# A change to a kernel

A Trainium2 kernel in raw Bass. Each change is traced through the code before it is run; then its result is given, and at the end why.

## The inputs

The reference program's inputs, by name, type and shape:

~~~text
x: float32 [1250, 768]
src: int32 [41250]
dst: int32 [41250]
L0_gnn_W: float32 [768, 768]
L0_gnn_b: float32 [768]
L1_gnn_W1: float32 [768, 1024]
L1_gnn_a_src1: float32 [4, 256]
L1_gnn_a_dst1: float32 [4, 256]
L1_gnn_b1: float32 [1024]
L1_gnn_g1: float32 [1024]
L1_gnn_be1: float32 [1024]
L1_gnn_Wr1: float32 [768, 1024]
L1_gnn_br1: float32 [1024]
L1_gnn_W2: float32 [1024, 768]
L1_gnn_a_src2: float32 [1, 768]
L1_gnn_a_dst2: float32 [1, 768]
L1_gnn_b2: float32 [768]
L1_gnn_g2: float32 [768]
L1_gnn_be2: float32 [768]
L1_gnn_Wr2: float32 [1024, 768]
L1_gnn_br2: float32 [768]
~~~

## The kernel

This version passes the check below. Parts that the changes do not touch are left out, as marked.

~~~python
from contextlib import ExitStack
import concourse.bass as bass
from concourse import mybir
P = 128
N = 1250
T = -(-N // P)
NP = T * P
LAST = N - (T - 1) * P
E = 41250
ET = -(-E // P)
D = 768
KD = D // P
H, HID = 4, 256
HC = H * HID
KH = HC // P
HS = HID + 2
XS = D + 2
WSCALE = 64.0
# ... lines 19 to 22 left out
WD = 16
NB = NP // WD
SUBS = P // WD
# ... lines 26 to 49 left out
C1 = 5
W1C = C1 * P
PSLOTS = 5
ESLOTS = 6
# ... lines 54 to 61 stand in the diff
EARLY = len(NORM_AT)
LAYER2 = ["tr2", "x0", "tr3", "x1", "x2", "tr4", "x3", "tr5", "x4", "tr6", "r0", "x5", "tr7", "r1", "tr8", "x6", "tr9", "x7", "x8", "x9"]
# ... lines 64 to 67 left out
HALVES = T // C1
E2SLOTS, F2SLOTS = 4, 2
AHEAD = 2
# ... lines 71 to 77 stand in the diff
    return banks_read(users[-1] // C1, users[-1] % C1 + 1) if users else 0
def banks_read(ch, n):
    return ch * 2 * C1 + n
# ... lines 81 to 83 left out
KB = 1024
def gnn_program(nc, x, src, dst, W0, b0, W1, a_src1, a_dst1, b1, g1, be1, Wr1, br1,
                W2, a_src2, a_dst2, b2, g2, be2, Wr2, br2, out):
    dt = mybir.dt
    f32, f16, bf16, i32, i16, u16 = dt.float32, dt.float16, dt.bfloat16, dt.int32, dt.int16, dt.uint16
# ... lines 89 to 91 left out
    with ExitStack() as ctx:
        def sem(name):
            return ctx.enter_context(nc.semaphore(name))
        ARENA = 207 * KB
        arena = ctx.enter_context(nc.sbuf_tensor("arena", [P, ARENA // 4], f32))
        psum = ctx.enter_context(nc.psum_tensor("psum", [P, 8 * 512], f32))
        def at(byte, shape, dtype, parts=P):
            n = 1
            for s in shape:
                n *= s
            size = n * bytes_of[dtype]
            assert byte % 4 == 0 and byte + size <= ARENA, (byte, shape)
            v = arena[0:parts, byte // 4:byte // 4 + -(-size // 4)]
            if dtype != f32:
                v = v.bitcast(dtype)
            v = v[:, 0:n]
            if len(shape) == 2:
                v = v.rearrange("p (a b) -> p a b", a=shape[0])
            elif len(shape) == 3:
                v = v.rearrange("p (a b c) -> p a b c", a=shape[0], b=shape[1])
            return v
        pos = 0
        def small(shape, dtype, parts=P):
            nonlocal pos
            v = at(pos, shape, dtype, parts)
            n = 1
            for s in shape:
                n *= s
            pos += -(-n * bytes_of[dtype] // 4) * 4
            return v
        ident = small([P], f32)
# ... lines 123 to 126 left out
        ones_h = small([2], f16)
        half = small([T], f32)
# ... lines 129 to 135 stand in the diff
        stats = small([2, 6], f32)
        mv = small([2], f32)
        veps = small([1], f32)
        rstd = small([1], f32)
# ... lines 140 to 150 left out
        uv = small([8, T], f32)
# ... lines 152 to 161 left out
        par_rows = at(4 * KB, [4, HC], f32)
        CT = at(20 * KB, [T, NP], u16)
        assert T * NP * 2 == 25 * KB
# ... lines 165 to 173 stand in the diff
        assert 4 * ETP + 4 * NB <= 16 * 10 * T + 8 * C1
        RING = G * (T * WD + P) * 2
        ring_key = [at(4 * KB + i * RING, [GP, T * WD, 2], f16) for i in range(KSLOTS)]
# ... lines 177 to 210 left out
        x1t_hi = at(95 * KB, [KD, NP], f16)
        x1t_lo = at(110 * KB, [KD, NP], f16)
# ... lines 213 to 216 left out
        xl = [xl_pairs[h // 2][:, h % 2] for h in range(H)]
        a_junk = at(180 * KB, [8, HID], bf16)
# ... lines 219 to 234 stand in the diff
        w2 = [w2_rows[:, k] for k in range(KH - 1)] + [w2_last]
        assert 45 * KB + (KH - 1) * W2_ROW <= 66 * KB + 64
# ... lines 237 to 271 left out
        p_deg, p_flag = bank(7, 2 * T), psum[0:1, 512 * 7 + 32:512 * 7 + 33]
        p_neg = [psum[:, 512 * i:512 * i + NP // 2].bitcast(f16) for i in (6, 0)]
# ... lines 274 to 279 stand in the diff
        p_row2 = [psum[:, 3072:3072 + W2C], psum[:, 0:W2C]]
# ... lines 281 to 287 stand in the diff
        uv_d = nc.dram_tensor("uv_scratch", [8 * NP], f32).ap()
# ... lines 289 to 303 stand in the diff
            ln2_var ln2_rstd r2_in0 r2_in1 r2_used out_ok out_dma
            par_b0 par_a1s par_a1d par_br1 par_b1 par_g1 par_be1 par_a2s par_a2d par_br2 par_b2 par_g2 par_be2
# ... lines 306 to 310 left out
            def steps_done(new=0):
                nonlocal here
                here += new
                return here + before
# ... lines 315 to 340 left out
        def _(sp):
# ... lines 342 to 348 left out
            def weights(i, ks=None):
                for k in ks if ks is not None else range(W_ROWS[i][1]):
                    q = W_FIRST[i] + k
                    slots = len(W_STAGE[i])
                    before = q - (slots if k >= slots else 6)
                    if before >= 0:
                        sp.wait_ge(S["w_hi"], before + 1)
                        sp.wait_ge(S["w_lo"], before + 1)
                    sp.dma_start(W_STAGE[i][k % slots], W_ROWS[i][0][k * P:(k + 1) * P, :]).then_inc(S[f"w_in{q % 6}"], 16)
# ... lines 358 to 382 left out
            for h in range(3):
                sp.dma_start(as_row[h], everywhere(as_d[h * NP:(h + 1) * NP])).then_inc(S[f"asr{h}"], 16)
            sp.wait_ge(S["w_lo"], W_FIRST[3])
            dot_row(0)
            dot_row(1)
            def rows(c, h):
                sp.wait_ge(S["uv_free"], c * H + h + 1)
# ... lines 390 to 397 stand in the diff
                    sp.wait_ge(S["uv_rows"], 1)
                    sp.dma_start(uv_d.rearrange("(r p) -> r p", p=P), rows_sb).then_inc(S["uv_dram"], 16)
# ... lines 400 to 417 stand in the diff
            residual(1)
# ... lines 419 to 423 left out
            sp.wait_ge(S["w2a_ok"], KH - 1)
            weights(3, [0])
            sp.wait_ge(S["w2a_ok"], KH)
            weights(3, [1])
            for name, row, slot in (("par_br2", br2, 3), ("par_be2", be2, 2)):
                sp.dma_start(par_rows[:, slot, 0:D], everywhere(row)).then_inc(S[name], 16)
            sp.dma_start(r_early, x1_d[0]).then_inc(S["xb_in0"], 16)
            rows(1, 1)
# ... lines 432 to 449 stand in the diff
                sp.wait_ge(S["r2_sb"], t + 1)
                sp.dma_start(r2_d[t], r_early if t < AHEAD_R else r2_st[t % 2]).then_inc(S[f"r2_out{t % 2}"], 16)
# ... lines 452 to 458 stand in the diff
            sp.wait_ge(S["neg_out"], 16)
            sp.wait_ge(S["xl2_done"], T)
            for t in range(T):
                sp.dma_start(neg2[t], neg_d[:, t * NP:(t + 1) * NP]).then_inc(S[f"x_in{t}"], 16)
# ... lines 463 to 476 left out
            for m in range(2):
                cols = slice(m * D // 2, (m + 1) * D // 2)
# ... lines 479 to 482 left out
        def _(pool):
# ... lines 484 to 492 left out
            pool.iota(t_io, [[1, EG * P]], base=0, **loose).then_inc(S["iotas"], 1)
            pool.memset(ident, 0.0).then_inc(S["ident_ok"], 1)
            pool.memset(ident_w, 0.0).then_inc(S["ident_ok"], 1)
            pool.wait_ge(S["ident_ok"], 2)
            for m, shift, width in ((ident, 0, P), (ident_w, SELF, SELF + T * WD)):
                pool.affine_select(out=m, in_=m, compare_op=ALU.not_equal, fill=1.0, base=shift,
                                   pattern=[[-1, width]], channel_multiplier=1).then_inc(S["ident_ok"], 1)
            pool.wait_ge(S["ident_ok"], 4)
            pool.tensor_scalar(less_h, ident_h, -1.0, None, ALU.mult).then_inc(S["iotas"], 1)
# ... lines 502 to 516 stand in the diff
            pool.wait_ge(S["dinv_ok"], 1)
            pool.tensor_tensor(dinv, deg, half, ALU.pow).then_inc(S["dinv_ok"], 1)
            pool.sem_inc(S["gcn_rstd"], 1)
            with pool.Fori(0, T) as t:
# ... lines 521 to 530 stand in the diff
            pool.wait_ge(S["w_lo"], W_FIRST[2])
            for pair in xl_pairs:
# ... lines 533 to 557 stand in the diff
                    pool.memset(xl2_hi[:, :, D:D + 2], 1.0).then_inc(S["xl2_ones"], 1)
            pool.wait_ge(S["h1_ok"], T)
            param("par_g2", g2, 1, D)
            param("par_b2", b2, 0, D)
            pool.sem_inc(S["ln2_rstd"], 1)
            def root(n, js):
                pool.wait_ge(S["ln2_var"], n + 1)
                pool.wait_ge(S["ln2_rstd"], n + 1)
                pool.tensor_tensor(rstd2[:, js], veps2[:, js], half[:, js], ALU.pow).then_inc(S["ln2_rstd"], 1)
# ... lines 567 to 573 left out
        def _(pe):
            pe.wait_ge(S["ident_ok"], 4)
            pe.wait_ge(S["keys_prep"], 2)
            for g in range(EG):
# ... lines 578 to 593 stand in the diff
                    pe.wait_ge(S["h_read"], t - 1)
                else:
                    pe.wait_ge(S["ident_ok"], 4)
# ... lines 597 to 612 left out
            def product(o, lhs, rhs, t, kn, width, ks=None, begun=False):
                for k in ks or range(kn):
                    for n, part in enumerate(lhs):
                        for m, w in enumerate(rhs[:2 - n]):
                            for a in range(0, width, 512):
                                b = min(a + 512, width)
                                ins = pe.matmul(o[:, a:b], part[:, k, ds(t * P, P)], w[:, k, a:b],
                                                start=(not begun and k == 0 and n == 0 and m == 0), stop=(k == kn - 1 and n == 1))
                return ins
            NODE_PARTS = {"hh": (xt_hi, w0_hi), "lh": (xt_lo, w0_hi), "hl": (xt_hi, w0_lo)}
            def node_parts(t, k, names, counted=False):
                for name in names:
                    part, w = NODE_PARTS[name]
# ... lines 626 to 657 left out
            def count_block(b, counted):
# ... lines 659 to 663 left out
                t, row = b // SUBS, b % SUBS * WD
# ... lines 665 to 707 left out
            for q in range(T * KD - HELD, T * KD):
# ... lines 709 to 715 stand in the diff
            with pe.Fori(0, T // 2) as i:
# ... lines 717 to 735 left out
            pe.sem_inc(S["x1t_lo_ok"], 2)
            pe.sem_inc(S["xl_read"], 2)
# ... lines 738 to 743 left out
            for what, t, *k in X1_ORDER:
# ... lines 745 to 757 left out
                elif what == "part":
                    if k[0] == 0:
                        if t == 0:
                            pe.wait_ge(S["gcn_read"], T + 2)
                            pe.wait_ge(S["w_lo"], W_FIRST[2])
                        pe.wait_ge(S["x1t_lo_ok"], t + 3)
                        pe.wait_ge(S["xl_read"], t + 1)
# ... lines 765 to 767 left out
                elif t >= 2:
                    pe.wait_ge(S["x1t_lo_ok"], t + 3)
# ... lines 770 to 792 stand in the diff
                for k in ks:
                    for n, part in enumerate((h1t_hi[t], h1t_lo[t])):
                        for m, w in enumerate(rhs[:2 - n]):
# ... lines 796 to 799 left out
            def xl2_tile(t):
                pe.wait_ge(S["h1t_lo_ok"], t + 1)
                product2(p_x[X2_SLOT[t]], t, W2_WIDE, range(KH), XS).then_inc(S["xl2_done"], 1)
# ... lines 803 to 809 stand in the diff
            def attend1(n):
                ch, k = n // T, n % T
                pe.wait_ge(S["pf_ok"], n + 1)
# ... lines 813 to 820 stand in the diff
            for n in range(H * T):
                attend1(n)
            for n in range(H * T):
# ... lines 824 to 854 left out
            for t in range(AHEAD_R, T):
# ... lines 856 to 861 left out
                elif t in UV2_AT:
                    half = UV2_AT.index(t)
# ... lines 864 to 891 left out
        def _(act):
            def cast(out_, in_, signal, scale=1.0):
                act.activation(out_, in_, ACT.Copy, scale=scale).then_inc(signal, 1)
            def weights(i, ks=None):
                for k in ks if ks is not None else range(W_ROWS[i][1]):
                    q = W_FIRST[i] + k
                    act.wait_ge(S[f"w_in{q % 6}"], 16 * (q // 6 + 1))
                    cast(W_PARTS[i][0][k], W_STAGE[i][k % len(W_STAGE[i])], S["w_hi"], WSCALE)
# ... lines 900 to 927 left out
            for t in range(T):
# ... lines 929 to 931 left out
                act.activation(hs_hi[:, t, :], h_sb[:, t, :], ACT.Copy, scale=dinv[:, t:t + 1]).then_inc(S["hs_hi_ok"], 1)
            act.wait_ge(S["hs_lo_ok"], T)
            weights(1)
            for what, t, *_ in X1_ORDER:
                if what == "tr":
                    act.wait_ge(S["x1_tr"], t + 1)
                    cast(x1t_hi[:, :, t * P:(t + 1) * P], p_tr[t % 2].rearrange("p (k n) -> p k n", k=KD), S["x1t_hi_ok"])
                elif what == "xl":
# ... lines 940 to 958 stand in the diff
                    first = ATT_BANKS[ch][a]
                    act.activation(ssum[:, a:b], p_att[:, first:first + b - a, HID:HID + 1].rearrange("p j n -> p (j n)"), ACT.Copy)
                for j in range(C1):
                    cast(att[ch // H * C1 + j][:, ch % H * HID:(ch % H + 1) * HID], p_att[:, ATT_BANKS[ch][j], 0:HID], S["att_read"])
            def scale(ch):
                act.wait_ge(S["rsum_ok"], ch + 1)
                act.wait_ge(S["att_read"], banks_read(ch, C1))
                for j in range(C1):
                    part = att[ch // H * C1 + j][:, ch % H * HID:(ch % H + 1) * HID]
                    act.activation(part, part, ACT.Copy, scale=rsum[:, j:j + 1]).then_inc(S["att_read"], 1)
            def exps(n):
                ch, k, s = n // T, n % T, n % ESLOTS
                if k == EVICT_AT and ch:
                    evict(ch - 1)
                if k == SCALE_AT and ch:
                    scale(ch - 1)
                act.wait_ge(S["larger_ok"], n + 1)
# ... lines 976 to 982 stand in the diff
                if n in W2_AT:
                    k = W2_AT.index(n)
                    act.wait_ge(S["p_free"], (H + 1 + (k > 2) + (k == KH - 1)) * T)
                    weights(3, [k])
                    if k == KH - 1:
                        act.wait_ge(S["w2a_split"], 2)
# ... lines 989 to 1017 stand in the diff
            act.wait_ge(S["as2_rows"], 1)
            cast(as2_row[:, 0:1024], p_as2[0], S["asr2"])
            cast(as2_row[:, 1024:NP], p_as2[1], S["asr2"])
            def shift_rows(half):
                act.wait_ge(S["uv2_rows"], half + 1)
                for part, row in enumerate((u2_row, v2_row)):
                    cast(row[:, half * W2C:(half + 1) * W2C], p_row2[part], S["uvr2"])
            def exps2(n):
                half, k = n // T, n % T
# ... lines 1027 to 1052 left out
        def _(dve):
            steps_done, enter_loop, leave_loop = step_count()
            def weights(i, ks=None):
                for k in ks if ks is not None else range(W_ROWS[i][1]):
                    q = W_FIRST[i] + k
                    dve.wait_ge(S[f"w_in{q % 6}"], 16 * (q // 6 + 1))
                    dve.wait_ge(S["w_hi"], q + 1)
                    dve.scalar_tensor_tensor(W_PARTS[i][1][k], W_STAGE[i][k % len(W_STAGE[i])], WSCALE, W_PARTS[i][0][k],
                                             ALU.mult, ALU.subtract).then_inc(S["w_lo"], 1)
# ... lines 1062 to 1064 left out
            dve.tensor_reduce(tmm[:, 0, :], dst_f, axis=AX.X, op=ALU.min).then_inc(S["keys_prep"], 1)
            dve.tensor_reduce(tmm[:, 1, :], dst_f, axis=AX.X, op=ALU.max).then_inc(S["keys_prep"], 1)
# ... lines 1067 to 1070 left out
            dve.scalar_tensor_tensor(key_f, hi_i, float(KS), dst_f, ALU.mult, ALU.add).then_inc(S["keys_prep"], 1)
            dve.tensor_copy(lo_f, lo_i).then_inc(S["keys_prep"], 1)
# ... lines 1073 to 1076 left out
            dve.wait_ge(S["iotas"], 1)
# ... lines 1078 to 1084 stand in the diff
            dve.scalar_tensor_tensor(r_b, p_min, thr[:, 1:2], r_a, ALU.is_lt, ALU.mult).then_inc(S["dve"], 1)
            dve.wait_ge(S["dve"], steps_done(1))
            dve.scalar_tensor_tensor(r_c, r_b, -RANGE_BIG, t_io, ALU.mult, ALU.add).then_inc(S["dve"], 1)
            dve.wait_ge(S["dve"], steps_done(1))
            dve.scalar_tensor_tensor(r_d, t_io, 1.0, r_b, ALU.add, ALU.mult).then_inc(S["dve"], 1)
# ... lines 1090 to 1094 left out
            dve.tensor_scalar(span[:, 0:1], span[:, 0:1], RANGE_BIG, None, ALU.add).then_inc(S["dve"], 1)
            dve.wait_ge(S["dve"], steps_done(1))
            dve.tensor_scalar(span[:, 1:2], span[:, 1:2], 1.0, None, ALU.max).then_inc(S["dve"], 1)
            dve.wait_ge(S["dve"], steps_done(1))
# ... lines 1099 to 1110 stand in the diff
            dve.tensor_tensor(groups, end_t, first_t, ALU.subtract).then_inc(S["dve"], 1)
            dve.wait_ge(S["dve"], steps_done(1))
            dve.tensor_scalar(groups, groups, float(G - 1), float(G_INVERSE), ALU.add, ALU.mult).then_inc(S["dve"], 1)
# ... lines 1114 to 1117 left out
            dve.tensor_scalar(g_latest, groups, float(-G), float(ETP), ALU.mult, ALU.add).then_inc(S["dve"], 1)
# ... lines 1119 to 1130 left out
            def xt_low(t):
                dve.wait_ge(S["xt_hi_ok"], t + 1)
                cols = slice(t * P, (t + 1) * P)
# ... lines 1134 to 1153 left out
            def low_counts(t):
                dve.wait_ge(S["blk_free"], (t + 1) * SUBS)
                cols = slice(t * P, (t + 1) * P)
                dve.tensor_tensor(c_lo[:, t], CT[:, :, cols], c_hi[:, :, cols], ALU.subtract).then_inc(S["clo_ok"], 1)
# ... lines 1158 to 1166 left out
                    dve.tensor_scalar(key_s[(t + 1) % 2], key_s[t % 2], float(-P), None, ALU.add).then_inc(S["key_shift"], 1)
# ... lines 1168 to 1173 left out
            dve.wait_ge(S["deg_done"], T)
            dve.tensor_copy(deg_hi, p_deg[:, 0:T]).then_inc(S["dve"], 1)
            dve.wait_ge(S["dve"], steps_done(1))
            dve.tensor_tensor(deg, p_deg[:, T:2 * T], deg_hi, ALU.add).then_inc(S["dinv_ok"], 1)
            dve.wait_ge(S["dinv_ok"], 1)
            dve.tensor_scalar(zz[:, 0, :], deg, float(F16_EXACT), None, ALU.is_gt).then_inc(S["dve"], 1)
# ... lines 1180 to 1186 stand in the diff
                dve.scalar_tensor_tensor(hs_lo[:, t, :], h_sb[:, t, :], dinv[:, t:t + 1], hs_hi[:, t, :],
                                         ALU.mult, ALU.subtract).then_inc(S["hs_lo_ok"], 1)
            def moments(y, width, signal):
# ... lines 1190 to 1193 left out
                dve.bn_aggr(mv, stats.rearrange("p a b -> p (a b)")).then_inc(S["dve"], 1)
# ... lines 1195 to 1218 left out
                dve.tensor_scalar(neg[:, t, :], p_neg[t % 2], 0.0, NEG_BIG, ALU.is_equal, ALU.mult).then_inc(S["neg_ok"], 1)
# ... lines 1220 to 1235 left out
            def xl_evict(t):
                for i, pair in enumerate(xl_pairs):
                    cols = slice(2 * i * HID, 2 * (i + 1) * HID)
# ... lines 1239 to 1241 left out
            for what, t, *_ in X1_ORDER:
# ... lines 1243 to 1246 left out
                elif what == "xl":
# ... lines 1248 to 1254 left out
                    weights(2, WR1_AT.get(t, ()))
            dve.wait_ge(S["dve"], steps_done())
            dve.tensor_scalar(asd, asd_w, 1 / WSCALE, None, ALU.mult).then_inc(S["as_ok"], 1)
# ... lines 1258 to 1265 stand in the diff
                dve.wait_ge(S[f"w2a_in{k % 2}"], 16 * (k // 2 + 1))
# ... lines 1267 to 1308 left out
            def xl2_low(t):
                p = p_x[X2_SLOT[t]]
                dve.wait_ge(S["xl2_hi_ok"], t + 1)
                dve.tensor_scalar(asd[:, 0:2, t:t + 1].rearrange("p j a -> p (j a)"), p[:, D:XS], 1 / WSCALE, None, ALU.mult).then_inc(S["dve"], 1)
                steps_done(1)
                dve.scalar_tensor_tensor(xl2_lo[:, t, 0:D], p[:, 0:D], 1 / WSCALE, xl2_hi[:, t, 0:D],
                                         ALU.mult, ALU.subtract).then_inc(S["xl2_lo_ok"], 1)
# ... lines 1316 to 1320 left out
            def larger(n):
                ch, k, s = n // T, n % T, n % ESLOTS
# ... lines 1323 to 1331 left out
            def make_weights(n):
                ch, k, s = n // T, n % T, n % ESLOTS
# ... lines 1334 to 1340 left out
                dve.scalar_tensor_tensor(pf[n % PSLOTS], ee[s], 1.0, CT[:, k, ds(ch // H * W1C, W1C)],
                                         ALU.min, ALU.mult).then_inc(S["pf_ok"], 1)
            def norm_start(t):
# ... lines 1344 to 1362 stand in the diff
            for n in range(H * T):
                if n in DOT_AT:
# ... lines 1365 to 1375 stand in the diff
                    norm_start(NORM_AT[n])
                make_weights(H * T + n)
                if n in NORM_AT:
                    norm_end(NORM_AT[n])
            def xb_sum(t):
                xb = r_early if t < AHEAD_R else xb_ld[t % 2]
                dve.wait_ge(S[f"xb_in{t % 2}"], 16 * (t // 2 + 1))
                dve.tensor_tensor(xb, xb, par_rows[:, 3, 0:D], ALU.add).then_inc(S["dve"], 1)
                dve.wait_ge(S["dve"], steps_done(1))
            def r2_evict(t):
                dve.wait_ge(S["r2_done"], t + 1)
                if t >= 2:
# ... lines 1388 to 1437 stand in the diff
            xb_sum(2)
            xl2_low(9)
# ... lines 1440 to 1462 left out
            for n in range(HALVES * T):
                half, k, e = n // T, n % T, ee1[n % E2SLOTS]
# ... lines 1465 to 1491 left out
            def finish(first, end, n, read):
# ... lines 1493 to 1537 left out
                for j in js:
                    for m in range(2 if end == T else 1):
                        cols = slice(m * D // 2, (m + 1) * D // 2) if end == T else slice(0, D)
# ... lines 1541 to 1565 left out
~~~

## The check

Each version is built for the chip and then run in the instruction-level simulator with its race detector on. The run must end, and the outputs must be finite and agree with the reference within bounds. A version can fail by a data race, a semaphore race, a deadlock, NaN or inf, wrong values, a read of memory that it has not written, or a refusal by the build. The simulator fills memory that was never written with NaN and refuses most reads of bytes that still belong to an earlier tile.

## Change 1, to the kernel above

~~~diff
--- before.py
+++ after.py
@@ -54,8 +54,10 @@
 LEAD = 2
 EVICT_AT, SUMS_AT, SCALE_AT = 4, 5, 8
 NORM_AT = {9: 0, 18: 1}
-TR_AT = {11: 0, 20: 1}
-H1_AT = {19: 0, 29: 1}
+Z_AT = {13: 0, 22: 1}
+TR_AT = {12: 0, 21: 1}
+RELU_AT = {20: 0, 29: 1}
+H1_AT = {22: 0, 31: 1}
 W2_AT = (21, 23, 25, 28, 31, 33, 35, 38)
 DOT_AT = {12: 4, 20: 5, 28: 6, 36: 7}
 EARLY_DOTS = KH - len(DOT_AT)
@@ -71,7 +73,8 @@
 PAIRS = 3
 LAST_CUT = D + 1 - 512
 R2_AFTER = {1: 5, 4: 6, 7: 7, 10: 8, 13: 9}
-ATT_BANKS = [[(ch * C1 + j) % 8 for j in range(C1)] for ch in range(H)]
+R1_CUTS = (0, 512, 1024, N)
+ATT_BANKS = [[(5 + ch * C1 + j) % 8 for j in range(C1)] for ch in range(H)]
 ATT_BANKS += [[(4 + ch * C1 + j) % 6 for j in range(C1)] for ch in range(H)]
 def bank_reader(ch, j):
     users = [c * C1 + i for c in range(ch) for i in range(C1) if ATT_BANKS[c][i] == ATT_BANKS[ch][j]]
@@ -129,7 +132,6 @@
         flag_i = small([1], i32)
         over = small([1], f32)
         ones_f = small([1], f32)
-        not_first = small([1], f32)
         deg = small([T], f32)
         deg_hi = small([T], f32)
         dinv = small([T], f32)
@@ -165,9 +167,10 @@
         assert 4 * ETP <= 16 * 10 * T and pos >= late_pos + 16 * 10 * T
         less_h = at(125 * KB, [P], f16)
         tmm = at(125 * KB + 256, [2, EG], f32)
-        ones_row = at(206 * KB + 768, [P], f16, 2)
-        br1_parts = at(154 * KB, [HC], f16, 2)
-        br1_less = at(184 * KB, [HC // 2], f32, 2)
+        par_lines = at(154 * KB, [P], f32, 3 * KH)
+        par_cols = at(206 * KB + 768, [3 * KH], f32)
+        ln_scale = at(206 * KB + 768 + 96, [T], f32)
+        ln_bias = at(206 * KB + 768 + 96 + 4 * T, [T], f32)
         lo_s = at(late_pos, [2 * ETP], i16)
         key_s = [at(204 * KB + 4 * ETP * i, [2 * ETP], i16) for i in range(2)]
         packed = at(late_pos + 4 * ETP, [NB], i32, 1)
@@ -219,16 +222,16 @@
         wr1_hi = at(126 * KB, [KD, HC], f16)
         wr1_lo = at(138 * KB, [KD, HC], f16)
         wstr1 = [at(150 * KB, [HC], f32), at(65 * KB + 256, [HC], f32)]
-        as_row = [at(b * KB, [NP], f32) for b in (156, 161, 180)]
+        as_row = [at(b * KB, [NP], f32) for b in (156, 161, 181)]
         junk = [at(166 * KB + 2560 * i, [NP], bf16) for i in range(2)]
-        r_st = [at(172 * KB, [HC], f32), at(176 * KB, [HC], f32)]
+        r_st = [at(171 * KB, [N], f32), at(176 * KB, [N], f32)]
         pf = [at(66 * KB + 64 + 2560 * i, [W1C], f32) for i in range(PSLOTS)]
         ee = [at(79 * KB + 2560 * i, [W1C], f32) for i in range(ESLOTS)]
         att = [at((b + 4 * j) * KB, [HC], f32) for b in (95, 126) for j in range(C1)]
-        r_ld = [at(115 * KB, [HC], f32), at(119 * KB, [HC], f32)]
+        r_ld = [at(115 * KB, [KH, P], f32), at(119 * KB, [KH, P], f32)]
         h1t_hi = [at((b + 2 * j) * KB, [KH, P], f16) for b in (146, 95) for j in range(C1)]
         h1t_lo = [at((b + 2 * j) * KB, [KH, P], f16) for b in (156, 105) for j in range(C1)]
-        uv_row = [[at(b * KB + 2560 * i, [W1C], f32) for i in range(2)] for b in (180, 166)]
+        uv_row = [[at(b * KB + 2560 * i, [W1C], f32) for i in range(2)] for b in (181, 166)]
         W2_ROW = 2 * 2 * XS
         w2_rows = at(45 * KB, [KH - 1, 2, XS], f16)
         w2_last = at(186 * KB, [2, XS], f16)
@@ -274,6 +277,8 @@
         p_out = [psum[:, 1024 * i:1024 * i + D] for i in range(2)]
         p_tr = [psum[:, 3072:3072 + D], psum[:, 0:D]]
         p_rows = bank(1, P, 80)
+        p_cols = psum[:, 512 + P:512 + P + 3 * KH]
+        p_r1 = [[psum[:, 512 * b:512 * b + 512] for b in banks] for banks in ((6, 7, 0), (2, 3, 4))]
         p_x = [psum[:, 1024 + 1024 * i:2048 + 1024 * i] for i in range(2)]
         p_att = psum.rearrange("p (b n) -> p b n", b=8)
         p_h = psum[:, 512 * 6:512 * 8]
@@ -281,7 +286,7 @@
         p_as2 = [psum[:, 3072:4096], psum[:, 0:NP - 1024]]
         p_att2 = [psum[:, 2048 * i:2048 * i + 2048].rearrange("p (j n) -> p j n", j=C2) for i in range(2)]
         x1_d = nc.dram_tensor("x1_scratch", [T, P, D], f32).ap()
-        r1_d = nc.dram_tensor("r1_scratch", [T, P, HC], f32).ap()
+        r1_d = nc.dram_tensor("r1_scratch", [KH, P, N], f32).ap()
         r2_d = nc.dram_tensor("r2_scratch", [T, P, D], f32).ap()
         neg_d = nc.dram_tensor("neg_scratch", [P, T * NP], bf16).ap()
         as_d = nc.dram_tensor("as_scratch", [8 * NP], f32).ap()
@@ -289,15 +294,15 @@
         def everywhere(row):
             return row.rearrange("(a n) -> a n", a=1).to_broadcast([P, row.shape[0]])
         S = {n: sem(n) for n in """
-            pads src_in dst_in iotas ident_ok keys_prep keys_tr tile_rows ranges_f ranges_t ranges_i key_shift
+            pads src_in dst_in iotas ident_ok keys_prep set_up ranges_f ranges_i key_shift
             keys_ready0 keys_ready1 keys_ready2 keys_ready3 keys_free0 keys_free1 keys_free2 keys_free3 blk_done blk_free
             x_in0 x_in1 x_in2 x_in3 x_in4 x_in5 x_in6 x_in7 x_in8 x_in9 x_tr xt_hi_ok xt_lo_ok h_done h_read hs_hi_ok hs_lo_ok
-            w_in0 w_in1 w_in2 w_in3 w_in4 w_in5 w_hi w_lo clo_ok deg_done dinv_ok over_ok flag_done flag_ok
+            w_in0 w_in1 w_in2 w_in3 w_in4 w_in5 w_hi w_lo clo_ok deg_done dinv_ok over_ok flag_done
             neg_tr neg_ok gcn_done gcn_read gcn_var gcn_rstd x1_ok x1_out
             x1_tr x1t_hi_ok x1t_lo_ok as_ok as_tr as_rows as_dram asr0 asr1 max_ok
             xl_done xl_read xl_ones r1_done r1_read br1_ok r1_out0 r1_out1 neg_out
             uv_free uv_ok uv_tr uv_rows uv_dram uvr0 uvr1 ex_ok larger_ok pf_ok p_free rsum_ok att_read
-            ln_var ln_rstd h1_ok h1_tr h1t_hi_ok h1t_lo_ok r_in0 r_in1
+            ln_var ln_rstd ln_ready h1_ok h1_tr relu_ok h1_sum h1t_hi_ok h1t_lo_ok r_in0 r_in1
             w2a_in0 w2a_in1 w2a_ok w2a_split w2x_ok as2_ok as2_rows asr2
             xl2_done xl2_hi_ok xl2_lo_ok xl2_ones r2_done r2_sb r2_out0 r2_out1 xb_in0 xb_in1
             uv2_ok uv2_rows uvr2 ex2_ok g2_ok pf2_ok ph2_ok pl2_ok att2_done att2_read
@@ -390,8 +395,8 @@
                 for part in range(2):
                     sp.dma_start(uv_row[h % 2][part],
                                  everywhere(uv_d[(part * H + h) * NP + c * W1C:(part * H + h) * NP + (c + 1) * W1C])).then_inc(S[f"uvr{h % 2}"], 16)
-            for t in range(T):
-                if t == T - 2:
+            for t in range(KH):
+                if t == KH - 2:
                     sp.wait_ge(S["uv_ok"], 1)
                     dot_row(2)
                     dot_row(3)
@@ -400,18 +405,18 @@
                     sp.wait_ge(S["uv_dram"], 16)
                     rows(0, 0)
                     rows(0, 1)
-                if t == T // 2:
+                if t == KH // 2:
                     sp.wait_ge(S["max_ok"], 1)
                     sp.dma_start(as_row[0], everywhere(as_d[3 * NP:4 * NP])).then_inc(S["asr0"], 16)
                 sp.wait_ge(S["r1_read"], t + 1)
                 sp.dma_start(r1_d[t], r_st[t % 2]).then_inc(S[f"r1_out{t % 2}"], 16)
-            sp.wait_ge(S["r1_out0"], 16 * (T // 2))
-            sp.wait_ge(S["r1_out1"], 16 * (T // 2))
-            sp.wait_ge(S["uv_ok"], 1)
+            sp.wait_ge(S["r1_out0"], 16 * (KH // 2))
+            sp.wait_ge(S["r1_out1"], 16 * (KH // 2))
             def residual(t):
                 if t >= 2:
-                    sp.wait_ge(S["h1_ok"], t - 1)
-                sp.dma_start(r_ld[t % 2], r1_d[t]).then_inc(S[f"r_in{t % 2}"], 16)
+                    sp.wait_ge(S["h1_sum"], t - 1)
+                nodes = min(P, N - t * P)
+                sp.dma_start(r_ld[t % 2][:, :, 0:nodes], r1_d[:, :, t * P:t * P + nodes].rearrange("c p n -> p c n")).then_inc(S[f"r_in{t % 2}"], 16)
             dot_row(4)
             dot_row(5)
             residual(0)
@@ -432,18 +437,18 @@
             rows(1, 2)
             weights(3, [2])
             rows(1, 3)
+            weights(3, range(3, KH))
             residual(2)
             residual(3)
-            weights(3, range(3, KH))
             sp.wait_ge(S["larger_ok"], 2 * H * T)
             weights(4, [0, 1])
             residual(4)
             weights(4, [2, 3])
             residual(5)
+            weights(4, [4, 5])
             residual(6)
-            weights(4, [4, 5])
+            weights(4, [6, 7])
             residual(7)
-            weights(4, [6, 7])
             residual(8)
             residual(9)
             def r2_store(t):
@@ -452,7 +457,7 @@
             r2_store(0)
             sp.wait_ge(S["r2_out0"], 16)
             sp.dma_start(r_early, x1_d[1]).then_inc(S["xb_in1"], 16)
-            sp.wait_ge(S["h1_tr"], T)
+            sp.wait_ge(S["h1t_lo_ok"], T - 1)
             for t in (2, 3):
                 sp.dma_start(xb_ld[t % 2], x1_d[t]).then_inc(S[f"xb_in{t % 2}"], 16)
             r2_store(1)
@@ -502,15 +507,12 @@
             pool.memset(ones_h, 1.0).then_inc(S["iotas"], 1)
             pool.memset(ones_f, 1.0).then_inc(S["iotas"], 1)
             pool.memset(x_sb[:, T - 1, :], 0.0).then_inc(S["pads"], 1)
-            pool.memset(ones_row, 1.0).then_inc(S["br1_ok"], 1)
-            pool.tensor_scalar(not_first, ident[:, 0:1], -1.0, None, ALU.add).then_inc(S["br1_ok"], 1)
             pool.memset(half, -0.5).then_inc(S["half_ok"], 1)
             def param(name, row, slot, n=HC):
                 pool.dma_start(par_rows[:, slot, 0:n], everywhere(row)).then_inc(S[name], 16)
             flat = "h c -> (h c)"
             pool.wait_ge(S["blk_done"], NB)
             param("par_b0", b0, 2, D)
-            param("par_br1", br1, 3)
             param("par_a1s", a_src1.rearrange(flat), 0)
             param("par_a1d", a_dst1.rearrange(flat), 1)
             pool.wait_ge(S["half_ok"], 1)
@@ -521,10 +523,6 @@
                 pool.wait_ge(S["gcn_var"], t + 1)
                 pool.wait_ge(S["gcn_rstd"], t + 1)
                 pool.tensor_tensor(rstd, veps, half[:, 0:1], ALU.pow).then_inc(S["gcn_rstd"], 1)
-            pool.wait_ge(S["par_br1"], 16)
-            pool.wait_ge(S["br1_ok"], 2)
-            pool.tensor_scalar(par_rows[0:2, 3, :], par_rows[0:2, 3, :], WSCALE, None, ALU.mult).then_inc(S["br1_ok"], 1)
-            pool.wait_ge(S["br1_ok"], 3)
             pool.wait_ge(S["x1_ok"], T)
             param("par_b1", b1, 2)
             pool.wait_ge(S["neg_tr"], T)
@@ -533,25 +531,16 @@
                 pool.memset(pair[:, :, :, HID:HID + 2], 1.0).then_inc(S["xl_ones"], 1)
             pool.wait_ge(S["x1_tr"], T)
             pool.wait_ge(S["x1_out"], 16 * T)
-            pool.tensor_copy(br1_parts, par_rows[0:2, 3, :]).then_inc(S["br1_ok"], 1)
-            pool.wait_ge(S["br1_ok"], 4)
-            for i in range(2):
-                cols = slice(i * HC // 2, (i + 1) * HC // 2)
-                pool.tensor_scalar(br1_less, br1_parts[:, cols], not_first[0:2], None, ALU.mult).then_inc(S["br1_ok"], 1)
-                pool.wait_ge(S["br1_ok"], 5 + 2 * i)
-                pool.tensor_tensor(br1_parts[:, cols], br1_less, par_rows[0:2, 3, cols], ALU.add).then_inc(S["br1_ok"], 1)
-                pool.wait_ge(S["br1_ok"], 6 + 2 * i)
+            for i, (name, row) in enumerate((("par_br1", br1), ("par_g1", g1), ("par_be1", be1))):
+                pool.dma_start(par_lines[i * KH:(i + 1) * KH], row.rearrange("(c p) -> c p", p=P)).then_inc(S[name], 16)
             param("par_a2s", a_src2.rearrange(flat), 3, D)
             pool.wait_ge(S["xl_read"], T + 2)
             param("par_a2d", a_dst2.rearrange(flat), 2, D)
-            pool.wait_ge(S["as_rows"], 1)
-            param("par_g1", g1, 1)
-            param("par_be1", be1, 0)
             pool.sem_inc(S["ln_rstd"], 1)
             for t in range(T):
                 pool.wait_ge(S["ln_var"], t + 1)
                 pool.wait_ge(S["ln_rstd"], t + 1)
-                pool.tensor_tensor(rstd, veps, half[:, 0:1], ALU.pow).then_inc(S["ln_rstd"], 1)
+                pool.tensor_tensor(ln_scale[:, t:t + 1], veps, half[:, 0:1], ALU.pow).then_inc(S["ln_rstd"], 1)
                 if t == EARLY:
                     pool.wait_ge(S["p_free"], 2 * H * T)
                     pool.wait_ge(S["w_lo"], W_FIRST[4])
@@ -578,16 +567,16 @@
                 for m, o in enumerate((p_min, p_max)):
                     last = pe.matmul(o[:, g * P:(g + 1) * P], tmm[:, m, g:g + 1].to_broadcast([P, NB]), ident,
                                      start=True, stop=True)
-            last.then_inc(S["tile_rows"], 1)
+            last.then_inc(S["set_up"], 1)
             pe.wait_ge(S["keys_prep"], 4)
             for g in range(EG):
                 pe.transpose(p_key[:, g * P:(g + 1) * P], key_f[:, g, :], ident)
                 last = pe.transpose(p_lo3[:, g * P:(g + 1) * P], lo_f[:, g, :], ident)
-            last.then_inc(S["keys_tr"], 1)
+            last.then_inc(S["set_up"], 1)
             pe.wait_ge(S["ranges_f"], 1)
             for c in range(2):
                 last = pe.matmul(p_rng[:, c * NB:(c + 1) * NB], span[:, c:c + 1], ident[0:NB, 0:NB], start=True, stop=True)
-            last.then_inc(S["ranges_t"], 1)
+            last.then_inc(S["set_up"], 1)
             def transposes(t):
                 pe.wait_ge(S[f"x_in{t}"], 16)
                 if t >= 2:
@@ -709,7 +698,7 @@
                 project_nodes(q // KD, q % KD)
             pe.wait_ge(S["over_ok"], 1)
             pe.matmul(p_flag, over, ones_f, start=True, stop=True).then_inc(S["flag_done"], 1)
-            pe.wait_ge(S["flag_ok"], 1)
+            pe.wait_ge(S["over_ok"], 2)
             big = pe.alloc_register("big_counts")
             pe.reg_load(big, flag_i[0:1, 0:1])
             pe.sem_inc(S["gcn_read"], 2)
@@ -770,23 +759,31 @@
                     pe.wait_ge(S["xl_read"], t + 1)
                     product(p_x[t % 2], (x1t_hi, x1t_lo), (w1_hi, w1_lo), t, KD, HC).then_inc(S["xl_done"], 1)
             pe.wait_ge(S["w_lo"], W_FIRST[3])
-            pe.wait_ge(S["br1_ok"], 8)
-            for t in range(T):
-                o = p_x[t % 2]
-                if t < 2:
-                    pe.wait_ge(S["xl_read"], T + 1 + t)
-                else:
-                    pe.wait_ge(S["r1_read"], t - 1)
-                for a in (0, 512):
-                    pe.matmul(o[:, a:a + 512], ones_row, br1_parts[:, a:a + 512], start=True, stop=False)
-                product(o, (x1t_hi, x1t_lo), (wr1_hi, wr1_lo), t, KD, HC, range(KD // 2), True)
-                if t == 0:
+            pe.wait_ge(S["neg_ok"], T)
+            pe.wait_ge(S["x1t_lo_ok"], T + 2)
+            def r1_rows(c, ks):
+                for k in ks:
+                    for w, part in ((wr1_hi, x1t_hi), (wr1_hi, x1t_lo), (wr1_lo, x1t_hi)):
+                        for o, a, b in zip(p_r1[c % 2], R1_CUTS, R1_CUTS[1:]):
+                            last = pe.matmul(o[:, 0:b - a], w[:, k, c * P:(c + 1) * P], part[:, k, a:b],
+                                             start=(k == 0 and w is wr1_hi and part is x1t_hi), stop=(k == KD - 1 and w is wr1_lo))
+                return last
+            for c in range(KH):
+                if c == 1:
+                    pe.wait_ge(S["xl_read"], T + 2)
+                elif c >= 2:
+                    pe.wait_ge(S["r1_read"], c - 1)
+                if c == KH - 1:
+                    pe.wait_ge(S["uv_ok"], 1)
+                    pe.transpose(p_rows, uv.rearrange("p a t -> p (a t)"), ident).then_inc(S["uv_tr"], 1)
+                r1_rows(c, range(KD // 2))
+                if c == 0:
                     pe.wait_ge(S["as_ok"], 1)
                     pe.transpose(p_rows, asd.rearrange("p a t -> p (a t)"), ident).then_inc(S["as_tr"], 1)
-                elif t == T - 2:
-                    pe.wait_ge(S["uv_ok"], 1)
-                    pe.transpose(p_rows, uv.rearrange("p a t -> p (a t)"), ident).then_inc(S["uv_tr"], 1)
-                product(o, (x1t_hi, x1t_lo), (wr1_hi, wr1_lo), t, KD, HC, range(KD // 2, KD), True).then_inc(S["r1_done"], 1)
+                    for name in ("par_br1", "par_g1", "par_be1"):
+                        pe.wait_ge(S[name], 16)
+                    pe.transpose(p_cols, par_lines, ident[0:3 * KH, 0:3 * KH]).then_inc(S["as_tr"], 1)
+                r1_rows(c, range(KD // 2, KD)).then_inc(S["r1_done"], 1)
             pe.wait_ge(S["uv_rows"], 1)
             pe.wait_ge(S["xl_ones"], 2)
             def product2(o, t, rhs, ks=range(KH), width=D):
@@ -803,7 +800,7 @@
             def h1_transposes(t):
                 pe.wait_ge(S["h1_ok"], t + 1)
                 if t:
-                    pe.wait_ge(S["h1t_lo_ok"], t)
+                    pe.wait_ge(S["relu_ok"], t)
                 for k in range(KH):
                     last = pe.transpose(p_h[:, k * P:(k + 1) * P], att[t][:, k * P:(k + 1) * P], ident)
                 last.then_inc(S["h1_tr"], 1)
@@ -813,8 +810,10 @@
                 for j in range(C1):
                     if k == 0 and bank_reader(ch, j):
                         pe.wait_ge(S["att_read"], bank_reader(ch, j))
-                    elif ch == 0 and k == 0 and j in (2, 4):
-                        pe.wait_ge(S["r1_read"], T - 2 + j // 2)
+                    elif ch == 0 and k == 0 and j == 1:
+                        pe.wait_ge(S["r1_read"], KH - 1)
+                    if ch == 1 and k == 0 and j == 0:
+                        pe.wait_ge(S["r1_read"], KH)
                     last = pe.matmul(p_att[:, ATT_BANKS[ch][j], 0:HID + 1], pf[n % PSLOTS][:, j * P:(j + 1) * P],
                                      xl[ch % H][:, k, 0:HID + 1], start=(k == 0), stop=(k == T - 1))
                 last.then_inc(S["p_free"], 1)
@@ -940,19 +939,33 @@
                     weights(2, WR1_AT.get(t, ()))
             act.sem_inc(S["uv_free"], 2)
             def r1_evict(t):
+                if t == 0:
+                    act.wait_ge(S["br1_ok"], 1)
                 act.wait_ge(S["r1_done"], t + 1)
                 if t >= 2:
                     act.wait_ge(S[f"r1_out{t % 2}"], 16 * (t // 2))
-                cast(r_st[t % 2], p_x[t % 2], S["r1_read"], 1 / WSCALE)
+                for o, a, b in zip(p_r1[t % 2], R1_CUTS, R1_CUTS[1:]):
+                    last = act.activation(r_st[t % 2][:, a:b], o[:, 0:b - a], ACT.Identity, bias=par_cols[:, t:t + 1], scale=1 / WSCALE)
+                last.then_inc(S["r1_read"], 1)
             act.wait_ge(S["xl_done"], T)
-            for t in range(T - 1):
+            for t in range(KH - 1):
                 r1_evict(t)
             def xl2_high(t):
                 act.wait_ge(S["xl2_done"], t + 1)
                 cast(xl2_hi[:, t, 0:D], p_x[X2_SLOT[t]][:, 0:D], S["xl2_hi_ok"], 1 / WSCALE)
+            def normalise(t):
+                act.wait_ge(S["ln_ready"], t + 1)
+                act.activation(att[t], att[t], ACT.Identity, bias=ln_bias[:, t:t + 1], scale=ln_scale[:, t:t + 1]).then_inc(S["h1_ok"], 1)
+            def relu(t):
+                act.wait_ge(S["h1_tr"], t + 1)
+                for k in range(KH):
+                    cols = slice(k * P, (k + 1) * P)
+                    last = act.activation(att[t][:, cols], p_h[:, cols], ACT.Relu, bias=par_cols[:, 2 * KH + k:2 * KH + k + 1],
+                                          scale=par_cols[:, KH + k:KH + k + 1])
+                last.then_inc(S["relu_ok"], 1)
             def h1_high(t):
-                act.wait_ge(S["h1_tr"], t + 1)
-                cast(h1t_hi[t], p_h.rearrange("p (k n) -> p k n", k=KH), S["h1t_hi_ok"])
+                act.wait_ge(S["h1_sum"], t + 1)
+                cast(h1t_hi[t], att[t].rearrange("p (k n) -> p k n", k=KH), S["h1t_hi_ok"])
             def evict(ch):
                 act.wait_ge(S["p_free"], (ch + 1) * T)
                 for a, b in bank_runs(ch):
@@ -976,7 +989,7 @@
                 act.activation(ee[s], ee[s], ACT.Exp, bias=as_s[:, ch % H, k:k + 1]).then_inc(S["ex_ok"], 1)
             for n in range(LEAD):
                 exps(n)
-            r1_evict(T - 1)
+            r1_evict(KH - 1)
             for n in range(LEAD, H * T):
                 exps(n)
             for n in range(H * T):
@@ -989,29 +1002,49 @@
                         for m, part in enumerate((w2a_hi, w2a_lo)):
                             cast(w2_rows[:, :, m, D:XS], part[:, 0:KH - 1, :], S["w2x_ok"])
                             cast(w2_last[:, m, D:XS], part[:, KH - 1, :], S["w2x_ok"])
+                if n in Z_AT:
+                    normalise(Z_AT[n])
+                if n in RELU_AT:
+                    relu(RELU_AT[n])
                 if n in H1_AT:
                     h1_high(H1_AT[n])
                 exps(H * T + n)
+            normalise(2)
             evict(2 * H - 1)
+            scale(2 * H - 1)
+            relu(2)
+            normalise(3)
+            weights(4, [0, 1])
             h1_high(2)
-            scale(2 * H - 1)
-            weights(4, [0, 1])
             xl2_high(0)
+            relu(3)
+            normalise(4)
             h1_high(3)
             weights(4, [2, 3])
             xl2_high(1)
+            normalise(5)
+            xl2_high(2)
+            relu(4)
+            h1_high(4)
             weights(4, [4, 5])
-            xl2_high(2)
-            h1_high(4)
+            normalise(6)
+            xl2_high(3)
+            relu(5)
+            h1_high(5)
             weights(4, [6, 7])
-            xl2_high(3)
-            h1_high(5)
             xl2_high(4)
+            relu(6)
+            normalise(7)
             h1_high(6)
             xl2_high(5)
+            relu(7)
+            normalise(8)
             h1_high(7)
+            relu(8)
+            normalise(9)
             h1_high(8)
             xl2_high(6)
+            relu(9)
             h1_high(9)
             for t in range(7, T):
                 xl2_high(t)
@@ -1078,7 +1111,7 @@
             for j in range(1, SUBS):
                 dve.tensor_scalar(key_io[j], key_io[0], float(j * WD), None, ALU.add).then_inc(S["dve"], 1)
             steps_done(SUBS - 1)
-            dve.wait_ge(S["tile_rows"], 1)
+            dve.wait_ge(S["set_up"], 1)
             dve.wait_ge(S["iotas"], IOTAS)
             dve.tensor_scalar(r_a, p_max, thr[:, 0:1], None, ALU.is_ge).then_inc(S["dve"], 1)
             dve.wait_ge(S["dve"], steps_done(1))
@@ -1099,12 +1132,12 @@
             dve.tensor_scalar(endm1, span[:, 1:2], -1.0, None, ALU.add).then_inc(S["dve"], 1)
             dve.wait_ge(S["dve"], steps_done(1))
             dve.tensor_tensor(span[:, 0:1], span[:, 0:1], endm1, ALU.min).then_inc(S["ranges_f"], 1)
-            dve.wait_ge(S["keys_tr"], 1)
+            dve.wait_ge(S["set_up"], 2)
             for shift in range(2):
                 dve.tensor_copy(key_s[0][:, shift * ETP:(shift + 1) * ETP], p_key[:, shift:shift + ETP]).then_inc(S["dve"], 1)
                 dve.tensor_copy(lo_s[:, shift * ETP:(shift + 1) * ETP], p_lo3[:, shift:shift + ETP]).then_inc(S["dve"], 1)
             steps_done(4)
-            dve.wait_ge(S["ranges_t"], 1)
+            dve.wait_ge(S["set_up"], 3)
             dve.tensor_copy(range_t, p_rng).then_inc(S["dve"], 1)
             dve.wait_ge(S["dve"], steps_done(1))
             first_t, end_t = range_t[:, 0:NB], range_t[:, NB:2 * NB]
@@ -1180,7 +1213,7 @@
             dve.wait_ge(S["dve"], steps_done(1))
             dve.tensor_reduce(over, zz[:, 0, :], axis=AX.X, op=ALU.max).then_inc(S["over_ok"], 1)
             dve.wait_ge(S["flag_done"], 1)
-            dve.tensor_copy(flag_i[0:1], p_flag).then_inc(S["flag_ok"], 1)
+            dve.tensor_copy(flag_i[0:1], p_flag).then_inc(S["over_ok"], 1)
             dve.wait_ge(S["dinv_ok"], 2)
             for t in range(T):
                 dve.wait_ge(S["hs_hi_ok"], t + 1)
@@ -1258,8 +1291,9 @@
             dve.wait_ge(S["as_ok"], 1)
             dve.tensor_scalar(as_s, asd[:, 0:H, :], SLOPE, None, ALU.mult).then_inc(S["dve"], 1)
             dve.wait_ge(S["dve"], steps_done(1))
-            dve.wait_ge(S["as_tr"], 1)
+            dve.wait_ge(S["as_tr"], 2)
             dve.tensor_copy(rows_sb, p_rows).then_inc(S["as_rows"], 1)
+            dve.tensor_copy(par_cols, p_cols).then_inc(S["br1_ok"], 1)
             dve.tensor_scalar(asd[:, 0:H, :], asd[:, 0:H, :], 1 - SLOPE, None, ALU.mult).then_inc(S["dve"], 1)
             dve.wait_ge(S["dve"], steps_done(1))
             def w2_dot(k):
@@ -1344,19 +1378,17 @@
                 y = att[t]
                 dve.wait_ge(S["att_read"], banks_read(t // C1 * H + H - 1, C1 + t % C1 + 1))
                 moments(y, HC, S["ln_var"])
-                dve.scalar_tensor_tensor(y, y, mv[:, 0:1], par_rows[:, 1, :], ALU.subtract, ALU.mult).then_inc(S["dve"], 1)
-                steps_done(1)
             def norm_end(t):
-                y = att[t]
                 dve.wait_ge(S["ln_rstd"], t + 2)
-                dve.wait_ge(S["dve"], steps_done())
-                dve.scalar_tensor_tensor(y, y, rstd, par_rows[:, 0, :], ALU.mult, ALU.add).then_inc(S["dve"], 1)
-                dve.wait_ge(S["dve"], steps_done(1))
+                dve.scalar_tensor_tensor(ln_bias[:, t:t + 1], mv[:, 0:1], -1.0, ln_scale[:, t:t + 1], ALU.mult, ALU.mult).then_inc(S["ln_ready"], 1)
+            def h1_sum(t):
+                dve.wait_ge(S["relu_ok"], t + 1)
                 dve.wait_ge(S[f"r_in{t % 2}"], (t // 2 + 1) * 16)
-                dve.scalar_tensor_tensor(y, y, 0.0, r_ld[t % 2], ALU.max, ALU.add).then_inc(S["h1_ok"], 1)
+                y = att[t].rearrange("p (k n) -> p k n", k=KH)
+                dve.tensor_tensor(y, y, r_ld[t % 2], ALU.add).then_inc(S["h1_sum"], 1)
             def h1_low(t):
                 dve.wait_ge(S["h1t_hi_ok"], t + 1)
-                dve.tensor_tensor(h1t_lo[t], p_h.rearrange("p (k n) -> p k n", k=KH), h1t_hi[t], ALU.subtract).then_inc(S["h1t_lo_ok"], 1)
+                dve.tensor_tensor(h1t_lo[t], att[t].rearrange("p (k n) -> p k n", k=KH), h1t_hi[t], ALU.subtract).then_inc(S["h1t_lo_ok"], 1)
             dve.wait_ge(S["neg_out"], 16)
             for n in range(LEAD):
                 larger(n)
@@ -1365,11 +1397,11 @@
                     w2_dot(DOT_AT[n])
                 make_weights(n)
             w2_dots_split()
-            dve.wait_ge(S["par_g1"], 16)
-            dve.wait_ge(S["par_be1"], 16)
             for n in range(H * T):
                 if n - 1 in W2_AT:
                     weights(3, [W2_AT.index(n - 1)])
+                if n in RELU_AT:
+                    h1_sum(RELU_AT[n])
                 if n in H1_AT:
                     h1_low(H1_AT[n])
                 if n in NORM_AT:
@@ -1388,50 +1420,53 @@
                     dve.wait_ge(S[f"r2_out{t % 2}"], 16 * (t // 2))
                 to, xb = (r_early, r_early) if t < AHEAD_R else (r2_st[t % 2], xb_ld[t % 2])
                 dve.scalar_tensor_tensor(to, p_x[R2_SLOT[t]][:, 0:D], 1 / WSCALE, xb, ALU.mult, ALU.add).then_inc(S["r2_sb"], 1)
-            norm_start(2)
-            norm_end(2)
+            def norm(t):
+                norm_start(t)
+                norm_end(t)
+            norm(2)
             sums(2 * H - 1)
-            norm_start(3)
+            norm(3)
+            h1_sum(2)
+            norm(4)
+            weights(4, [0, 1])
             h1_low(2)
-            norm_end(3)
-            weights(4, [0, 1])
-            norm_start(4)
             xl2_low(0)
+            h1_sum(3)
+            norm(5)
             h1_low(3)
-            norm_end(4)
             weights(4, [2, 3])
-            norm_start(5)
             xl2_low(1)
-            norm_end(5)
+            xl2_low(2)
+            h1_sum(4)
+            norm(6)
+            h1_low(4)
             weights(4, [4, 5])
-            xl2_low(2)
-            h1_low(4)
-            norm_start(6)
+            xl2_low(3)
+            h1_sum(5)
+            norm(7)
+            h1_low(5)
             weights(4, [6, 7])
-            norm_end(6)
-            xl2_low(3)
-            h1_low(5)
+            xl2_low(4)
             dve.wait_ge(S["par_br2"], 16)
             dve.wait_ge(S["par_be2"], 16)
             dve.tensor_tensor(par_rows[:, 3, 0:D], par_rows[:, 3, 0:D], par_rows[:, 2, 0:D], ALU.add).then_inc(S["dve"], 1)
             steps_done(1)
-            norm_start(7)
-            xl2_low(4)
-            norm_end(7)
+            h1_sum(6)
             h1_low(6)
+            norm(8)
             dve.wait_ge(S["dve"], steps_done())
             xb_sum(0)
-            norm_start(8)
             r2_evict(0)
-            norm_end(8)
             xl2_low(5)
+            h1_sum(7)
             h1_low(7)
-            norm_start(9)
+            norm(9)
+            h1_sum(8)
             xb_sum(1)
-            norm_end(9)
+            h1_low(8)
             r2_evict(1)
-            h1_low(8)
             xl2_low(6)
+            h1_sum(9)
             h1_low(9)
             xl2_low(7)
             xl2_low(8)
~~~

### Trace

1. Diff in order.
- Schedule tables: Z_AT and RELU_AT are new; TR_AT and H1_AT shift. R1_CUTS is new, and the first-half ATT_BANKS start at 5.
- `not_first`, ones_row, br1_parts and br1_less go. par_lines (154 KB), par_cols, ln_scale and ln_bias (206 KB+768) arrive.
- as_row[2] and uv_row[0] move to 181 KB. r_st is [N] at 171 and 176 KB; r_ld is [KH,P].
- PSUM: p_cols is in bank 1; p_r1 uses banks (6,7,0) and (2,3,4). r1_d becomes feature-major.
- Semaphores: set_up merges three, over_ok absorbs flag_ok; ln_ready, relu_ok and h1_sum are new.
- SP: eight r1 stores, residual gating, weights order. Pool: br1 split removed, three line DMAs, ln_scale.
- PE: r1_rows, transpose gates, attention gates. ACT: biased r1_evict, normalise, relu, h1_high. DVE: norm, h1_sum, h1_low, tail order.

2. SBUF bytes. r_st[0] is 175104..180104, below 180224. r_st[1] is 180224..185224, below as_row[2] at 185344, which ends at 190464 = 186 KB, where w2_last starts. junk ends at 171 KB. par_cols takes 96 bytes and ln_* 40 each: the last byte is 206 KB+944, inside 207 KB. r_st[1] now crosses a_junk (180..184 KB). Does a late use of a_junk race? Its use lines are left out; r_st[1] is first written after r1_done 2, and PE passes `pe.wait_ge(S["as_ok"], 1)` in c=0. Any use before as_ok is ordered; nothing printed shows a later one.

3. Merged semaphores. set_up is raised only by PE, in program order, and DVE waits 1, 2, 3 in the same order; the Trainium skill says matmuls complete in program order. over_ok is raised twice by DVE, the second after flag_done, which PE raises after its wait for 1. Neither threshold has two possible setters.

4. r1 on PE. c=0 writes banks 6,7,0 with widths 512, 512, 226. Earlier users there are p_neg and p_tr (each 6,7 and 0,1). `pe.wait_ge(S["neg_ok"], T)` and `x1t_lo_ok, T + 2` cover both (PE itself added 2). c=1 writes 2,3,4 after xl_read T+2, so both p_x slots are evicted. c=2 needs r1_read 1; c=7 needs 6. Each bank holds one group; start is true only for k=0, hi·hi, once per cut, and the last term is wr1_lo at k=5. The interleaved transposes go to bank 1, so they clear no open group's bits. Output is [features, nodes], lhsT 128 columns: legal.

5. Bank 1. p_rows is columns 0..79 and p_cols 128..151. PE writes both before as_tr reaches 2, and DVE waits `as_tr, 2` before reading, so there is no collision. The later uv transpose waits uv_ok, issued on DVE after both copies. par_lines [24,128] with ident[0:24,0:24] gives [128,24]; PE waits 16 on all three DMAs. Column order br1, g1, be1 matches t, KH+k, 2*KH+k. ACT waits br1_ok 1, now raised by DVE alone.

6. r1 stores. ACT evict(7) needs r1_out1 ≥ 48: stores 1, 3, 5, all issued before SP stops at t=6. At t=6 SP waits uv_ok, then uv_rows, which needs PE c=7's transpose, which needs r1_read 6, or evict(5). That needs r1_out1 32 (stores 1, 3): no cycle. Final waits 64 and 64 match four stores per slot. The removed uv_ok wait is covered by the one at t=6.

7. Attention banks. ch 0: 5,6,7,0,1; ch 1: 2,3,4,5,6; ch 2: 7,0,1,2,3; ch 3: 4,5,6,7,0. At ch 0, j=1 waits r1_read 7, freeing 6,7,0 (c=6); bank 5 was freed by xl_read, and bank 1 by uv_rows. At ch 1, j=0 waits r1_read 8 before bank 2. ch 1 j=3 (bank 5) goes through bank_reader. p_h (6,7) is first written after h1_ok 1; norm_start(0) waited banks_read(3, 6), so ch 3 is fully evicted. Second-half channels stay in 0..5.

8. Residual loads. r_ld overlaps x1t_lo (110..125 KB), and SP first waits for all r1 stores. t=9 has 98 nodes; columns 98..127 keep t=7's finite values, so no NaN. Those columns are padding nodes; their counts as sources are the existing masking's concern. residual(t) waits h1_sum t-1, so slot t-2 has been consumed.

9. Layer norm chain. Pool writes ln_scale column t, DVE waits ln_rstd t+2 and writes ln_bias, then ln_ready; ACT reads both after that. veps is reused only after that same wait, mv only after the wait on `dve` in the next `moments`. Counts on dve: both removed increments lose their steps_done(1). z = y·rstd − mu·rstd is right. PE transposes after h1_ok; relu writes att[t] after h1_tr, so the in-place overwrite is ordered; p_h is reused after relu_ok t. h1_sum, h1_high and h1_low chain by semaphore.

10. In-loop deadlock question. PE's TR entry 12 waits normalise(0), at ACT 13. Can ACT reach 13? exps needs larger two ahead, and DVE needs pf slots, five deep: with attends through HT+11 done, make_weights reaches HT+16. It can. ACT 20 relu(0), DVE 20 h1_sum(0), ACT 22 normalise(1) and h1_high(0), DVE 22 h1_low(0); PE 21 waits relu_ok 1 and h1_ok 2. ACT 28 wants p_free 60, available after PE passes 21. SP puts weights(3, 3..7) before residual(2), so n=28 is not blocked by h1_sum.

11. Tail. PE order tr2 x0 tr3 x1 x2 tr4 x3 tr5 x4 tr6 r0 x5 tr7 r1 tr8 x6 tr9. ACT relu(3) needs tr3, after x0; ACT xl2_high(2) precedes relu(4), matching x2 before tr4. DVE does xl2_low(1), (2) before h1_sum(4). relu(5) follows xl2_high(3); DVE norm(7) precedes h1_low(5), so normalise(7) is fed. r2_evict(0) precedes xl2_low(5), h1_sum(7), then residual(9) and r2_store(0), which feed xb_sum(1) after h1_sum(8). SP's h1t_lo_ok 9 is met by h1_low(8). No cycle appears; the slot waits for x and r tiles are in left-out lines.

12. Longer life of att. att[t] now lives until h1_low(t). h1t_hi[5] (95 KB) hits att[0], h1t_hi[9] att[2], h1t_lo[9] att[4]: each is written after the matching h1_low, since ACT's h1_high waits on a later h1_sum. xb_ld loads wait h1t_lo_ok 9, while att[9] (142..146 KB) and r_ld[1] remain live; xb_ld's address is left out, so this cannot be settled.

13. Weighing. No printed line gives a fault. The riskiest new access is relu writing att[t] in place over data PE has just transposed, closed by `act.wait_ge(S["h1_tr"], t + 1)`; the xb_ld overlay is the residual doubt, a possible race. The forecast is a pass.

Verdict before the run: it passes the check (chance of passing: 77 in 100).

### Result

The version passed the check.

## Why change 1 passed

A near version failed with a semaphore race:

~~~text
SemaphoreRace: DVE (I-11329) waits for semaphore $218 xb_in1 >= 16, which can be met by SP (I-280) (incremented it to 16) and also by SP (I-283) (incremented it to 32): on hardware the wait may pass after either.
~~~

From that version to this one:

~~~diff
--- before.py
+++ after.py
@@ -458,5 +458,5 @@
             sp.wait_ge(S["r2_out0"], 16)
             sp.dma_start(r_early, x1_d[1]).then_inc(S["xb_in1"], 16)
-            sp.wait_ge(S["h1t_lo_ok"], C1 + 2)
+            sp.wait_ge(S["h1t_lo_ok"], T - 1)
             for t in (2, 3):
                 sp.dma_start(xb_ld[t % 2], x1_d[t]).then_inc(S[f"xb_in{t % 2}"], 16)
~~~

The near version broke at the `xb_in1` count. SP raises it to 16 with the load of `x1_d[1]` into `r_early` and to 32 with the load of `x1_d[3]`. DVE's `xb_sum(1)` waits for 16. The message shows the rule: a wait that two increments can meet is a race when the second is ordered neither after the wait nor after the first.

What holds it is `sp.wait_ge(S["h1t_lo_ok"], T - 1)`, that is 9, placed between the two loads. `h1_low(t)` raises `h1t_lo_ok` once, so 9 needs `h1_low(8)`. In DVE's printed order that is `h1_sum(8)`, `xb_sum(1)`, `h1_low(8)`. DVE has therefore passed its wait for 16 before SP issues the second load.

The near version waited for `C1 + 2`, that is 7, which `h1_low(6)` meets. That stands before `xb_sum(1)`, so the load of tile 3 could reach 32 first; the message reports exactly 16 or 32 on `xb_in1`. Only that line differs.

`xb_in0` was safe either way: SP passes `r2_store(0)`, which waits `r2_sb` 1, and `r2_evict(0)` follows `xb_sum(0)`.

The trace in hindsight. No single step decided it: the forecast was right, but the `xb_in1` count was never examined. Step 11 took "SP's h1t_lo_ok 9 is met by h1_low(8)" only as liveness, missing that it also orders `xb_sum(1)` before the second increment. Step 13's riskiest access, the in-place relu, is correctly closed but is not where the near version broke.

Step 5 is false in "p_rows is columns 0..79": the transpose of `uv` or `asd`, 128 partitions by 80 columns, fills 80 partitions by 128 columns, so `p_rows` is columns 0..127 of bank 1. `p_cols` starts at column 128, so the two are still disjoint.

Step 10's "available after PE passes 21" holds but is later than needed: `p_free` rises once per attend, so 60 comes with the twentieth attend of the second half, index 19. PE's second loop is left out.

Steps 2, 8, 11 and 12 leaned on left-out lines (`a_junk` uses, padding, slot waits, `xb_ld`'s address). The pass settles those doubts for the simulator; chip behaviour is not run.

To carry over. When a change moves the wait that separates two DMA increments of one semaphore, or reorders the instructions behind it, check that the new threshold is raised after the consumer's wait for the first increment, or after that increment itself, not merely that it can be reached.
